# A change to a kernel

A Trainium2 kernel in raw Bass for eight cores. Each change is traced through the code before it is run; then its result is given, and at the end why.

## The inputs

From the reference program:

~~~python
kernel_name = 'mk_seq_postln_d1_jaxref_4096_18357c'
def setup_inputs(seed: int = 0):
    np.random.seed(seed)
    _w = jnp.asarray
    def _L0_attn_setup():
        import jax, jax.numpy as jnp
        import numpy as np
        NUM_HEADS = 32
        NUM_KV_HEADS = 8
        HEAD_DIM = 128
        HIDDEN = 4096
        BLOCK_SIZE = 16
        NUM_BLOCKS = 512
        BLOCKS_PER_REQ = 256
        B, S = (1, 2048)
        ROPE_BASE = 10000.0
        def _rope_cos_sin(seq_len, dim, dtype):
            inv_freq = 1.0 / ROPE_BASE ** (jnp.arange(0, dim, 2, dtype=jnp.float32) / dim)
            t = jnp.arange(seq_len, dtype=jnp.float32)
            freqs = jnp.outer(t, inv_freq)
            emb = jnp.concatenate([freqs, freqs], -1)
            return (jnp.cos(emb).astype(dtype), jnp.sin(emb).astype(dtype))
        def _rotate_half(x):
            d = x.shape[-1] // 2
            return jnp.concatenate([-x[..., d:], x[..., :d]], axis=-1)
        key = jax.random.key(seed)
        ks = jax.random.split(key, 6)
        sc = 0.02
        return {'hidden_states': jax.random.normal(ks[0], (B, S, HIDDEN), jnp.float32), 'k_cache': jax.random.normal(ks[1], (NUM_BLOCKS, NUM_KV_HEADS, BLOCK_SIZE, HEAD_DIM), jnp.float32), 'v_cache': jax.random.normal(ks[2], (NUM_BLOCKS, NUM_KV_HEADS, BLOCK_SIZE, HEAD_DIM), jnp.float32), 'Wq': jax.random.normal(ks[3], (HIDDEN, HIDDEN), jnp.float32) * sc, 'Wo': jax.random.normal(ks[4], (HIDDEN, HIDDEN), jnp.float32) * sc, 'block_table': jax.random.randint(ks[5], (BLOCKS_PER_REQ,), 0, NUM_BLOCKS, jnp.int32)}
    _L0_attn_in = _L0_attn_setup()
    def _L0_ffn_setup():
        import jax, jax.numpy as jnp
        import numpy as np
        UNITS = 4096
        INPUT_SIZE = 4096
        COMPRESSED = INPUT_SIZE * UNITS // 8
        key = jax.random.key(seed)
        k1, k2 = jax.random.split(key)
        x = jax.random.normal(k1, (2, 4096, INPUT_SIZE), dtype=jnp.float32)
        kernel = jax.random.randint(k2, (COMPRESSED,), -1, 2, dtype=jnp.int32).astype(jnp.int8)
        return {'x': x, 'kernel': kernel}
    _L0_ffn_in = _L0_ffn_setup()
    _d = {
        "L0_attn_hidden_states": _L0_attn_in["hidden_states"],
        "L0_attn_k_cache": _L0_attn_in["k_cache"],
        "L0_attn_v_cache": _L0_attn_in["v_cache"],
        "L0_attn_Wq": _L0_attn_in["Wq"],
        "L0_attn_Wo": _L0_attn_in["Wo"],
        "L0_attn_block_table": _L0_attn_in["block_table"],
        "L0_ffn_kernel": _L0_ffn_in["kernel"],
    }
    _x0 = _d["L0_attn_hidden_states"]
    _d["L0_attn_hidden_states"] = jax.random.normal(jax.random.fold_in(jax.random.key(seed), 1), (4, 4096, 4096), dtype=_x0.dtype)
    del _x0
    return _d
~~~

## The kernel

This version passes the check below. Lines that stand in the diff are not repeated here, as marked.

~~~python
import contextlib
import numpy as np
import ml_dtypes
import concourse.bass as bass
import concourse.mybir as mybir
from concourse.bass import IndirectOffsetOnAxis
from concourse.bass_utils import run_bass_kernel_spmd
F32 = mybir.dt.float32
BF16 = mybir.dt.bfloat16
I32 = mybir.dt.int32
I8 = mybir.dt.int8
AF = mybir.ActivationFunctionType
ALU = mybir.AluOpType
NCORES = 8
T = 2048
D = 4096
NH = 32
HD = 128
NKV = 8
NBLK, BS, NSEL = 512, 16, 256
HT = T // 2
NSTEP = 16
NU = 32
UNITS = NSTEP * 4 * NU
NROW = T // 128
NG = 4
NOB = 16
SCALE = float(np.float32(1.0) / np.float32(np.sqrt(np.float32(128.0))))
CSHIFT = 10.0
EPS = 1e-5
SEQ = 4096
_NC_CACHE = None
def _host_tables(core):
    inv_freq = (np.float32(1.0) /
                np.power(np.float32(10000.0),
                         np.arange(0, HD, 2, dtype=np.float32) / np.float32(HD)))
    t = np.arange(SEQ, dtype=np.float32)
    freqs = np.outer(t, inv_freq).astype(np.float32)
    emb = np.concatenate([freqs, freqs], -1)
    cos = np.cos(emb).astype(np.float32)
    sin = np.sin(emb).astype(np.float32)
    off = (core % 2) * T
    cosT = np.ascontiguousarray(cos[off:off + T].T)
    sinT = np.ascontiguousarray(sin[off:off + T].T)
    sinT[64:] = -sinT[64:]
# ... lines 46 to 66 stand in the diff
STAGED = {}
_seen = [0, 0]
for _it, _k in ITEM.items():
    _seen[_k % 2] += 32 if _it[0] == "k" else 16
# ... lines 71 to 104 stand in the diff
    return 24 + 4 * ((row - 12) // 2) + 2 * second + row % 2 + 1
class _Mem:
    pass
SEMS = (
    "d_const", "d_stg0", "d_stg1", "d_tr0", "d_tr1", "d_v0", "d_v1", "d_cs",
    "d_wst0", "d_wst1", "d_wl0", "d_wl1", "d_wos", "d_wb0", "d_wb1", "d_cx0", "d_cx1",
    "d_ct0", "d_ct1", "d_ct2", "d_ct3", "d_z0", "d_z1", "d_xs0", "d_xs1", "d_y0", "d_y1",
# ... lines 112 to 118 stand in the diff
def sync_program(e, m):
    def slot(it):
        return m.stg[ITEM[it] % 2]
    def transpose(it, out):
        e.wait_ge(m.d_stg[ITEM[it] % 2], STAGED[it])
        e.dma_start(out=out, in_=slot(it), transpose=True).then_inc(m.d_tr[ITEM[it] % 2], 16)
    def x_block(i):
        if i == 8:
            e.wait_ge(m.p_a, 64)
        o = (i % 8) * 128
        transpose(("x", i), m.xT.rearrange("p (c t) -> p c t", t=HT)[:, :, o:o + 128])
    def wq_block(n):
        if n >= 2:
            e.wait_ge(m.p_a, 2 * n - 2)
            e.wait_ge(m.d_wst[n % 2], 16 * min(n // 2, 16))
        if n < 32:
            transpose(("wq", n), m.wqT[n % 2].rearrange("p (c o) -> p c o", o=128))
        else:
            e.dma_start(out=m.wqT[n % 2], in_=m.wqTs[n - 32, :, :]).then_inc(m.d_wl[n % 2], 16)
    def wq_store(n):
        e.wait_ge(m.d_tr[ITEM["wq", n] % 2], _moved(("wq", n)))
# ... lines 140 to 146 stand in the diff
            e.wait_ge(m.d_wos, 16 * i)
        transpose(("wo", i), m.wor.rearrange("p (c o) -> p c o", o=128))
    def wo_store(i):
        e.wait_ge(m.d_tr[ITEM["wo", i] % 2], _moved(("wo", i)))
        e.dma_start(out=m.woTs[i, :, :], in_=m.wor).then_inc(m.d_wos, 16)
    def cx_store(hd):
        s, h = divmod(hd, 4)
        head = (s % 8) * 4 + h
        t0 = (s // 8) * HT
        e.wait_ge(m.g_cx, hd + 1)
        e.dma_start(out=m.ctx_s[head, :, t0:t0 + HT], in_=m.ctxn[hd % 2]
                    ).then_inc(m.d_cx[hd % 2], 16)
    def tables(half):
        if half:
            e.wait_ge(m.v_ro, 64)
        t0 = half * HT
        e.dma_start(out=m.cos, in_=m.cos_in[:, t0:t0 + HT]).then_inc(m.d_cs, 16)
        e.dma_start(out=m.sin, in_=m.sin_in[:, t0:t0 + HT]).then_inc(m.d_cs, 16)
    def wo_load(blk):
        if blk < 2:
            e.wait_ge(m.p_a, 128)
        else:
            e.wait_ge(m.p_w, 4 * (blk - 1))
        if blk < NOB:
            e.wait_ge(m.d_wos, 16 * (2 * blk + 2))
        b = blk % NOB
        for h in range(2):
            e.dma_start(out=m.woT[blk % 2][:, h * 4096:(h + 1) * 4096],
                        in_=m.woTs[2 * b + h, :, :]).then_inc(m.d_wb[blk % 2], 16)
    def cx_load(row):
        g, r = divmod(row, 4)
        if g:
            e.wait_ge(m.p_w, ((g - 1) * NOB + NOB - 1) * 4 + r + 1)
        for k in range(2):
            e.wait_ge(m.d_cx[k], 16 * (16 if row < 8 else 32))
        e.dma_start(out=m.ctxT[r].rearrange("p (h t) -> p h t", t=128),
                    in_=m.ctx_s[:, :, row * 128:(row + 1) * 128].rearrange("h d t -> d h t")
                    ).then_inc(m.d_ct[r], 16)
    def x_load(row):
# ... lines 186 to 192 stand in the diff
                    ).then_inc(m.d_z[row % 2], 16)
    def xs_transpose(row):
        e.wait_ge(m.v_fold, row + 1)
        if row >= 2:
            e.wait_ge(m.p_f, 2 * (row - 2) + 2)
        e.dma_start(out=m.xsT[row % 2].rearrange("p (c t) -> p c t", t=128),
                    in_=m.xsb[row % 2], transpose=True).then_inc(m.d_xs[row % 2], 16)
    def y_store(row):
        e.wait_ge(m.v_y, row + 1)
        e.dma_start(out=m.y_out[row * 128:(row + 1) * 128, :], in_=m.z[row % 2]
                    ).then_inc(m.d_y[row % 2], 16)
    e.dma_start(out=m.idx[:, :], in_=m.bt_in.rearrange("(b p) -> p b", p=128),
                allow_slow_non_contiguous=True).then_inc(m.d_const, 16)
    e.dma_start(out=m.ones[:, :], in_=m.ones_c).then_inc(m.d_const, 16)
    e.dma_start(out=m.konst[:, :], in_=m.konst_c).then_inc(m.d_const, 16)
    tables(0)
    for i in range(4):
        x_block(i)
# ... lines 211 to 250 stand in the diff
            for row in range(4):
                cx_load(row)
    wo_store(31)
    cx_store(63)
    for g in range(NG):
        for b in range(NOB):
            if g and b % 3 == 1 and b < 12:
                xs_transpose((g - 1) * 4 + b // 3)
            if g and b % 3 == 1 and 4 <= b <= 13:
                y_store((g - 1) * 4 + b // 3 - 1)
            if b == 14:
                x_load(g * 4)
            if g and b in (2, 5, 8):
                x_load((g - 1) * 4 + b // 3 + 1)
            if g * NOB + b + 2 < NG * NOB:
                wo_load(g * NOB + b + 2)
            if b == NOB - 1 and g + 1 < NG:
                for r in range(4):
                    cx_load((g + 1) * 4 + r)
    for row in (12, 14):
        if row == 14:
            x_load(14)
        x_load(row + 1)
        xs_transpose(row)
        xs_transpose(row + 1)
        y_store(row)
        y_store(row + 1)
    e.wait_ge(m.d_y[0], 16 * 8)
    e.wait_ge(m.d_y[1], 16 * 8)
def gpsimd_program(e, m):
    def stage(it):
        k = ITEM[it]
        kind, i = it
        if k >= 2:
            e.wait_ge(m.d_tr[k % 2], 16 * (k // 2))
        if kind != "k":
            src = {"x": m.x_in, "wq": m.wq_in, "wo": m.wo_in}[kind]
            e.dma_start(out=m.stg[k % 2], in_=src[i * 128:(i + 1) * 128, :]
                        ).then_inc(m.d_stg[k % 2], 16)
            return
        hk = i % NKV
        if i == 0:
            e.wait_ge(m.v_idx, 16)
        for b in range(2):
            e.indirect_dma_start(m.stg[k % 2][:, b * 2048:(b + 1) * 2048], None,
                                 m.kc_in.rearrange("b h r d -> (b h) (r d)"),
                                 IndirectOffsetOnAxis(m.idxh[:, b * 8 + hk:b * 8 + hk + 1], 0)
                                 ).then_inc(m.d_stg[k % 2], 16)
        if i >= 2:
            e.wait_ge(m.p_ctx, 128 * (i - 1))
        for b in range(2):
            e.indirect_dma_start(m.V[i % 2][:, b * 2048:(b + 1) * 2048], None,
                                 m.vc_in.rearrange("b h r d -> (b h) (r d)"),
# ... lines 304 to 344 stand in the diff
        e.dma_start(out=m.fw[:, c * 4096:(c + 1) * 4096],
                    in_=m.fk_in[c * 128:(c + 1) * 128, :]).then_inc(m.d_fk, 16)
def tensor_program(e, m):
    PA = m.PA
    in_bank = {6: None, 7: None}
    sums_in = {6: 0, 7: 0}
# ... lines 351 to 369 stand in the diff
            if sums_in[b]:
                e.wait_ge(m.v_rec, sums_in[b])
            in_bank[b] = a
        mm = e.matmul(bank(b), m.wqT[n % 2][:, c * 128:(c + 1) * 128],
                      m.xT[:, c * HT + tt * 512:c * HT + tt * 512 + 512],
                      start=(c == 0), stop=(c == 31))
# ... lines 376 to 394 stand in the diff
        hd, j = divmod(u, NU)
        if u % 128 == 0:
            e.wait_ge(m.d_v[s % 2], 32 * (s // 2 + 1))
        e.wait_ge(m.a_e, u + 1)
# ... lines 399 to 419 stand in the diff
        blk = g * NOB + b
        if w == 0:
            e.wait_ge(m.a_e, UNITS)
        if r == 0:
            e.wait_ge(m.d_wb[blk % 2], 32 * (blk // 2 + 1))
        if b == 0:
            e.wait_ge(m.d_ct[r], 16 * (g + 1))
        if w >= 4:
            e.wait_ge(m.v_w, w - 3)
        wo = m.woT[blk % 2].rearrange("p (h c o) -> p c h o", h=2, o=128)
        for c in range(NH):
            mm = e.matmul(bank(w % 4, 256), m.ctxT[r][:, c * 128:(c + 1) * 128], wo[:, c, :, :],
                          start=(c == 0), stop=(c == NH - 1))
        mm.then_inc(m.p_w, 1)
    def ffn(row, half):
        if half == 0:
            e.wait_ge(m.d_xs[row % 2], 16 * (row // 2 + 1))
            if row == 0:
                e.wait_ge(m.d_fk, 64)
                e.wait_ge(m.a_cx, 64)
                e.wait_ge(m.v_rec, 128)
        if row or half:
            e.wait_ge(m.v_f, 2 * row + half)
        xs = m.xsT[row % 2]
        for ic in range(4):
            for nn in range(4):
                o = ic * 4096 + half * 2048 + nn * 512
# ... lines 447 to 458 stand in the diff
        if j == 0 and hd:
            context(u - 1)
        elif j == 2:
            context(u - 2)
# ... lines 463 to 473 stand in the diff
            for r in range(4):
                out_tile(g, b, r)
                if g == 0 and b == 0 and r in (1, 2):
                    head_sums(63, r - 1)
                if g and b % 3 == 2 and b <= 11 and r == 1:
                    ffn((g - 1) * 4 + b // 3, 0)
                if g and b % 3 == 0 and 3 <= b <= 12 and r == 0:
                    ffn((g - 1) * 4 + b // 3 - 1, 1)
    for row in (12, 14):
        for k in range(2):
            ffn(row + k, 0)
            ffn(row + k, 1)
def scalar_program(e, m):
    PA = m.PA
    def evacuate(hd):
        e.wait_ge(m.p_ctx, NU * (hd + 1))
        if hd:
            e.wait_ge(m.g_cx, hd)
        e.copy(m.cxf, PA[:, 2048:3072]).then_inc(m.a_cx, 1)
    def deviation(row, second):
        st = m.stat[row % 2]
        e.wait_ge(m.v_p4 if second else m.v_p1, row + 1)
        e.activation(m.attnb[row % 8], m.z[row % 2], AF.Square, st[:, 2:3], 1.0,
                     accum_out=st[:, 3:4]).then_inc(m.a_sq, 1)
        e.wait_ge(m.a_sq, _std(row, second))
        e.activation(st[:, 4:5], st[:, 3:4], AF.Sqrt, m.konst[:, 1:2], 1.0 / D
                     ).then_inc(m.a_std, 1)
    e.wait_ge(m.d_const, 48)
# ... lines 502 to 515 stand in the diff
    evacuate(63)
    for row in range(12):
        deviation(row, 0)
        deviation(row, 1)
    for row in (12, 14):
        deviation(row, 0)
        deviation(row + 1, 0)
        deviation(row, 1)
        deviation(row + 1, 1)
def vector_program(e, m):
# ... lines 526 to 534 stand in the diff
        if a:
            e.wait_ge(m.g_q, a)
# ... lines 537 to 546 stand in the diff
        if hd:
            e.wait_ge(m.g_cx, hd)
        e.reciprocal(m.rcp[:, half * 512:(half + 1) * 512], PA[:, b * 512:b * 512 + 512]
                     ).then_inc(m.v_rec, 1)
    def step():
        nonlocal steps
        steps += 1
        return steps
    def out_tile(g, b, r):
        w = (g * NOB + b) * 4 + r
        row = g * 4 + r
# ... lines 558 to 565 stand in the diff
        st, z = m.stat[row % 2], m.z[row % 2]
        e.wait_ge(m.d_z[row % 2], 16 * (row // 2 + 1))
        e.wait_ge(m.v_w, ((row // 4) * NOB + NOB - 1) * 4 + row % 4 + 1)
        e.scalar_tensor_tensor(z, z, 1.0, m.attnb[row % 8], ALU.mult, ALU.add,
                               accum_out=st[:, 0:1]).then_inc(m.v_l, 1)
        e.wait_ge(m.v_l, step())
        e.tensor_scalar_mul(st[:, 2:3], st[:, 0:1], -1.0 / D).then_inc(m.v_p1, 1)
    def scale_rows(row, second, sem):
        st, z = m.stat[row % 2], m.z[row % 2]
        e.wait_ge(m.a_std, _std(row, second))
        e.reciprocal(st[:, 5:6], st[:, 4:5]).then_inc(m.v_l, 1)
        e.wait_ge(m.v_l, step())
        e.tensor_scalar(z, z, st[:, 2:3], st[:, 5:6], op0=ALU.add, op1=ALU.mult
                        ).then_inc(sem, 1)
    def fold(row):
        z = m.z[row % 2]
        scale_rows(row, 0, m.v_l)
        e.wait_ge(m.v_l, step())
        e.tensor_add(m.f1, z[:, 0:2048], z[:, 2048:4096]).then_inc(m.v_l, 1)
        e.wait_ge(m.v_l, step())
        e.tensor_add(m.f1[:, 0:1024], m.f1[:, 0:1024], m.f1[:, 1024:2048]).then_inc(m.v_l, 1)
        e.wait_ge(m.v_l, step())
        if row >= 2:
            e.wait_ge(m.d_xs[row % 2], 16 * (row // 2))
        e.tensor_add(m.xsb[row % 2], m.f1[:, 0:512], m.f1[:, 512:1024]).then_inc(m.v_fold, 1)
    def add_ffn(row, half):
        st, z = m.stat[row % 2], m.z[row % 2]
        zh = z[:, half * 2048:(half + 1) * 2048]
        e.wait_ge(m.p_f, 2 * row + half + 1)
        e.scalar_tensor_tensor(zh, zh, 1.0, PA[:, 2048:4096], ALU.mult, ALU.add,
                               accum_out=st[:, half:half + 1]).then_inc(m.v_f, 1)
        if half:
            e.wait_ge(m.v_f, 2 * row + 2)
            e.tensor_scalar(st[:, 2:3], st[:, 0:1], st[:, 1:2], -1.0 / D, op0=ALU.add,
                            op1=ALU.mult).then_inc(m.v_p4, 1)
    e.wait_ge(m.d_const, 48)
    for b in range(2):
# ... lines 603 to 641 stand in the diff
                if g == 0 and b == 0 and r in (1, 2):
                    invert(63, r - 1)
                if not g:
                    continue
                row = (g - 1) * 4 + b // 3
                if b % 3 == 1 and r == 0 and 4 <= b <= 13:
                    scale_rows(row - 1, 1, m.v_y)
                if b % 3 == 0 and r == 1 and 3 <= b <= 12:
                    add_ffn(row - 1, 1)
                if b % 3 == 0 and r == 1 and b <= 9:
                    add_rows(row)
                if b % 3 == 1 and r == 0 and b <= 10:
                    fold(row)
                if b % 3 == 2 and r == 2 and b <= 11:
                    add_ffn(row, 0)
    for row in (12, 14):
        add_rows(row)
        add_rows(row + 1)
        fold(row)
        fold(row + 1)
        add_ffn(row, 0)
        add_ffn(row, 1)
        add_ffn(row + 1, 0)
        add_ffn(row + 1, 1)
        scale_rows(row, 1, m.v_y)
        scale_rows(row + 1, 1, m.v_y)
def build_nc():
    nc = bass.Bass("TRN2", target_bir_lowering=False)
    m = _Mem()
    def dram(name, shape, dtype, kind="Internal"):
        return nc.dram_tensor(name, shape, dtype, kind=kind).ap()
    m.x_in = dram("x_in", [T, D], F32, "ExternalInput")
    m.wq_in = dram("wq_in", [D, D], F32, "ExternalInput")
    m.wo_in = dram("wo_in", [D, D], F32, "ExternalInput")
    m.kc_in = dram("kc_in", [NBLK, NKV, BS, HD], F32, "ExternalInput")
    m.vc_in = dram("vc_in", [NBLK, NKV, BS, HD], F32, "ExternalInput")
    m.bt_in = dram("bt_in", [NSEL], I32, "ExternalInput")
    m.fk_in = dram("fk_in", [512, D], I8, "ExternalInput")
    m.cos_in = dram("cos_in", [HD, T], BF16, "ExternalInput")
    m.sin_in = dram("sin_in", [HD, T], BF16, "ExternalInput")
    m.y_out = dram("y_out", [T, D], F32, "ExternalOutput")
    m.wqTs = dram("wqT_s", [32, 128, 4096], BF16)
    m.woTs = dram("woT_s", [32, 128, 4096], BF16)
    m.ctx_s = dram("ctx_s", [NH, HD, T], BF16)
    m.ones_c = nc.inline_tensor(np.ones((128, 128), dtype=np.float32), name="ones_c").ap()
    m.konst_c = nc.inline_tensor(
        np.tile(np.array([[-CSHIFT, EPS, 0.0, 0.0]], dtype=np.float32), (128, 1)),
        name="konst_c").ap()
    base = (nc.sbuf_base + 63) // 64 * 64
# ... lines 691 to 705 stand in the diff
    m.t1 = at("ta", 192512, 512, F32)
    m.t2 = at("tb", 194560, 512, F32)
    m.cos = at("cos", 196608, 1024, BF16)
    m.sin = at("sin", 198656, 1024, BF16)
# ... lines 710 to 717 stand in the diff
    m.xsb = [at(f"xsb{k}", 204800 + 1024 * k, 512, BF16) for k in range(2)]
    m.xsT = [at(f"xsT{k}", 206848 + 1024 * k, 512, BF16) for k in range(2)]
    m.idx = nc.alloc_sbuf_tensor_at("idx", [128, 2], I32, offset=base + 208896)
    m.idxh = nc.alloc_sbuf_tensor_at("idxh", [128, 16], I32, offset=base + 208960)
    m.ones = nc.alloc_sbuf_tensor_at("ones", [128, 128], F32, offset=base + 209024)
    m.konst = nc.alloc_sbuf_tensor_at("konst", [128, 4], F32, offset=base + 209536)
    m.stat = [nc.alloc_sbuf_tensor_at(f"stat{k}", [128, 8], F32, offset=base + 209600 + 32 * k)
              for k in range(2)]
    m.PA = nc.alloc_psum_tensor("PA", [128, 4096], F32)
    with contextlib.ExitStack() as es:
        s = {name: es.enter_context(nc.semaphore(name)) for name in SEMS}
        m.d_const, m.d_cs, m.d_wos, m.d_fk = s["d_const"], s["d_cs"], s["d_wos"], s["d_fk"]
        m.d_stg = [s["d_stg0"], s["d_stg1"]]
        m.d_tr = [s["d_tr0"], s["d_tr1"]]
        m.d_v = [s["d_v0"], s["d_v1"]]
        m.d_wst = [s["d_wst0"], s["d_wst1"]]
        m.d_wl = [s["d_wl0"], s["d_wl1"]]
        m.d_wb = [s["d_wb0"], s["d_wb1"]]
        m.d_cx = [s["d_cx0"], s["d_cx1"]]
        m.d_ct = [s["d_ct0"], s["d_ct1"], s["d_ct2"], s["d_ct3"]]
        m.d_z = [s["d_z0"], s["d_z1"]]
        m.d_xs = [s["d_xs0"], s["d_xs1"]]
        m.d_y = [s["d_y0"], s["d_y1"]]
# ... lines 741 to 747 stand in the diff
        with nc.Block() as block:
            @block.sync
            def _(e):
                sync_program(e, m)
            @block.gpsimd
            def _(e):
                gpsimd_program(e, m)
            @block.tensor
            def _(e):
                tensor_program(e, m)
            @block.vector
            def _(e):
                vector_program(e, m)
            @block.scalar
            def _(e):
                scalar_program(e, m)
    return nc
def _get_nc():
    global _NC_CACHE
    if _NC_CACHE is None:
        _NC_CACHE = build_nc()
    return _NC_CACHE
def kernel(L0_attn_hidden_states, L0_attn_k_cache, L0_attn_v_cache,
           L0_attn_Wq, L0_attn_Wo, L0_attn_block_table, L0_ffn_kernel):
    x = np.ascontiguousarray(np.asarray(L0_attn_hidden_states, dtype=np.float32)
                             .reshape(16384, D))
    wq = np.ascontiguousarray(np.asarray(L0_attn_Wq, dtype=np.float32))
    wo = np.ascontiguousarray(np.asarray(L0_attn_Wo, dtype=np.float32))
    kc = np.ascontiguousarray(np.asarray(L0_attn_k_cache, dtype=np.float32))
    vc = np.ascontiguousarray(np.asarray(L0_attn_v_cache, dtype=np.float32))
    bt = np.ascontiguousarray(np.asarray(L0_attn_block_table, dtype=np.int32))
    fk = np.ascontiguousarray(np.asarray(L0_ffn_kernel, dtype=np.int8).reshape(512, D))
    nc = _get_nc()
    in_maps = []
    for c in range(NCORES):
        cosT, sinT = _host_tables(c)
        in_maps.append({
            "x_in": np.ascontiguousarray(x[c * T:(c + 1) * T]),
            "wq_in": wq, "wo_in": wo, "kc_in": kc, "vc_in": vc,
            "bt_in": bt, "fk_in": fk,
            "cos_in": cosT, "sin_in": sinT,
        })
    res = run_bass_kernel_spmd(nc, in_maps, core_ids=list(range(NCORES)))
    out = np.concatenate([np.asarray(r["y_out"]) for r in res.results], axis=0)
    return out.reshape(4, 4096, 4096)
if __name__ == "__main__":
    build_nc()
    print("build ok")
~~~

## The check

Each version is built for the chip and then run in the instruction-level simulator with its race detector on. The run must end, and the outputs must be finite and agree with the reference within bounds. A version can fail by a data race, a semaphore race, a deadlock, NaN or inf, wrong values, a read of memory that it has not written, or a refusal by the build. The simulator fills memory that was never written with NaN and refuses most reads of bytes that still belong to an earlier tile.

## Change 1, to the kernel above

~~~diff
--- before.py
+++ after.py
@@ -46,21 +46,27 @@
     return cosT.astype(ml_dtypes.bfloat16), sinT.astype(ml_dtypes.bfloat16)
 def _staged_order():
     pro = ([("x", i) for i in range(4)] + [("wq", 0)] + [("x", i) for i in range(4, 8)]
-           + [("wq", 1), ("k", 0), ("wq", 2), ("wq", 3), ("wq", 4)])
-    heads = []
-    for hd in range(64):
-        one = []
-        if hd + 5 < 32:
-            one.append((3, ("wq", hd + 5)))
-        if hd == 28:
-            one += [(1 + 6 * i, ("x", 8 + i)) for i in range(6)]
-        if hd == 29:
-            one += [(5, ("x", 14)), (11, ("x", 15))]
-        if hd >= 32:
-            one.append((3, ("wo", hd - 32)))
+           + [("wq", 1), ("k", 0), ("wq", 2)])
+    heads = [[] for _ in range(64)]
+    heads[0] = [(3, ("wq", 3)), (12, ("wq", 4))]
+    heads[1] = [(1, ("k", 1)), (24, ("wq", 5))]
+    heads[2] = [(0, ("wq", 6)), (12, ("wq", 7))]
+    heads[3] = [(0, ("wq", 8)), (22, ("wq", 9))]
+    for hd in range(4, 27):
+        if hd % 4 == 1:
+            heads[hd].append((12, ("k", hd // 4 + 1)))
+            continue
+        if hd % 4 == 2:
+            heads[hd].append((12, ("wq", hd + 5)))
+        if hd + 6 < 32:
+            heads[hd].append((24 if hd % 4 == 2 else 12, ("wq", hd + 6)))
+    heads[28] = [(16, ("x", 8)), (24, ("x", 9))]
+    heads[29] = [(10, ("x", 10)), (18, ("x", 11)), (26, ("x", 12))]
+    heads[30] = [(2, ("x", 13)), (10, ("x", 14)), (18, ("x", 15)), (28, ("k", 8))]
+    for hd in range(32, 64):
+        heads[hd].append((3, ("wo", hd - 32)))
         if hd % 4 == 1 and hd // 4 + 1 < NSTEP:
-            one.append((17, ("k", hd // 4 + 1)))
-        heads.append(one)
+            heads[hd].append((17, ("k", hd // 4 + 1)))
     return pro, heads
 PRO, HEADS = _staged_order()
 ITEM = {it: k for k, it in enumerate(PRO + [it for one in HEADS for _, it in one])}
@@ -71,34 +77,32 @@
     STAGED[_it] = _seen[_k % 2]
 def _moved(it):
     return 16 * (ITEM[it] // 2 + 1)
-def _proj(s, slot):
-    if s == NSTEP - 1:
-        return 256
-    if s == 7:
-        return max(0, (slot - 47) * 256 // 80)
-    if slot < 0:
-        return 0
-    hd, j = divmod(slot, 32)
-    return 64 * hd + (2, 6, 6)[j] if j < 3 else 64 * hd + 2 * (j + 1)
+def _proj(u):
+    if u >= 0 and u % NU == 1:
+        u += 1
+    if u < 992:
+        return min(2048, 96 + 2 * (u + 1) + min(96, max(0, u - 31)))
+    if u < 1024:
+        return 2048 + 3 * (u - 991)
+    return min(4096, 2144 + 2 * (u - 1023))
 ROTATE = {}
-for _s in range(NSTEP - 1):
-    for _slot in range(128):
-        for _t in range(_proj(_s, _slot - 1) // 32, _proj(_s, _slot) // 32):
-            ROTATE.setdefault(_s * 128 + _slot + 1, []).append((_s + 1) * 8 + _t)
-VSUM = [j for j in range(2, NU) if j % 4 != 3]
-NV = len(VSUM) + 1
-NP = 7
-def _v_took(u):
-    j = u % NU
-    return NV * (u // NU) + VSUM.index({0: 2, 1: 5}.get(j, j)) + 1
-def _g_took(u):
-    j = u % NU
-    return NP * (u // NU) + max(j - 7, 0) // 4 + 1
+for _u in range(UNITS):
+    for _t in range(_proj(_u - 1) // 32, _proj(_u) // 32):
+        ROTATE.setdefault(_u + 1, []).append(_t)
+GG = 3
+NV = 7
+NP = 10
+TAKEN = (1, 1, 6, 7, 8, 9, 10)
+def _free(u):
+    hd, j = divmod(u, NU)
+    g = j // 4
+    if g == GG:
+        return "g_acc", NP * hd + 2 + j - 4 * GG
+    return "v_acc", NV * hd + g + (g < GG)
 def _sum_bank(hd, half):
     if hd == 63:
         return 7 - half
-    u = (hd + 1) * NU + (5, 9)[half]
-    return 7 - (_proj(u // 128, u % 128 - 1) // 32) % 2
+    return 7 - (_proj((hd + 1) * NU + (9, 11)[half] - 1) // 32) % 2
 def _std(row, second):
     if row < 12:
         return 2 * row + second + 1
@@ -112,7 +116,7 @@
     "d_fk",
     "p_a", "p_s", "p_ctx", "p_sum", "p_w", "p_f",
     "a_e", "a_cx", "a_sq", "a_std",
-    "v_idx", "v_ro", "v_acc", "v_m", "v_rec", "v_w", "v_l", "v_p1", "v_fold", "v_f", "v_p4",
+    "v_idx", "v_ro", "v_acc", "v_rec", "v_w", "v_l", "v_p1", "v_fold", "v_f", "v_p4",
     "v_y",
     "g_q", "g_acc", "g_cx",
 )
@@ -140,7 +144,7 @@
         e.dma_start(out=m.wqTs[n, :, :], in_=m.wqT[n % 2]).then_inc(m.d_wst[n % 2], 16)
     def k_block(s):
         if s >= 2:
-            e.wait_ge(m.p_s, 128 * (s - 1) + 1)
+            e.wait_ge(m.p_s, 128 * (s - 1))
         transpose(("k", s), m.K[s % 2].rearrange("p (c q) -> p c q", q=128))
     def wo_block(i):
         if i:
@@ -186,7 +190,8 @@
         if row < 2:
             e.wait_ge(m.p_sum, 128)
             e.wait_ge(m.g_cx, 64)
-            e.wait_ge(m.d_cx[1], 16 * 32)
+            for k in range(2):
+                e.wait_ge(m.d_cx[k], 16 * 32)
         else:
             e.wait_ge(m.d_y[row % 2], 16 * (row // 2))
         e.dma_start(out=m.z[row % 2], in_=m.x_in[row * 128:(row + 1) * 128, :]
@@ -211,40 +216,51 @@
     wq_block(0)
     for i in range(4, 8):
         x_block(i)
-    wq_store(0)
     wq_block(1)
     k_block(0)
+    wq_block(2)
+    wq_store(0)
     wq_store(1)
-    wq_block(2)
     wq_store(2)
-    wq_block(3)
-    wq_store(3)
-    wq_block(4)
     for hd in range(64):
-        if hd + 4 < 32:
-            wq_store(hd + 4)
+        if hd < 28 and hd != 2:
+            n = hd + 3 if hd == 0 else hd + 3 if hd == 1 else hd + 4
+            wq_block(n)
+            wq_store(n)
+        if hd == 2:
+            wq_block(5)
+            wq_store(5)
+        if hd in (28, 29):
+            wq_block(hd + 4)
+        if hd == 32:
+            wq_block(34)
         if hd == 29:
-            x_block(14)
-            cx_store(28)
-            x_block(15)
-            k_block(8)
-        if hd + 5 < 64:
-            wq_block(hd + 5)
-        if hd == 28:
-            tables(1)
             for i in range(8, 11):
                 x_block(i)
-        if hd and hd != 29:
+            tables(1)
+        if hd == 30:
+            x_block(12)
+            x_block(13)
+        if hd:
             cx_store(hd - 1)
-        if hd == 28:
-            for i in range(11, 14):
-                x_block(i)
+        if hd == 2:
+            wq_block(6)
+            wq_store(6)
+        if hd == 29:
+            x_block(11)
+        if hd == 30:
+            x_block(14)
+            x_block(15)
+        if 32 <= hd < 61:
+            wq_block(hd + 3)
+        if hd == 30:
+            k_block(8)
+        elif hd % 4 == 1 and hd // 4 + 1 < NSTEP and hd != 29:
+            k_block(hd // 4 + 1)
         if hd >= 32:
             if hd > 32:
                 wo_store(hd - 33)
             wo_block(hd - 32)
-        if hd % 4 == 1 and hd // 4 + 1 < NSTEP and hd != 29:
-            k_block(hd // 4 + 1)
         if hd == 62:
             wo_load(0)
             wo_load(1)
@@ -304,41 +320,59 @@
                                  IndirectOffsetOnAxis(m.idxh[:, b * 8 + hk:b * 8 + hk + 1], 0)
                                  ).then_inc(m.d_v[i % 2], 16)
     def rotated(a):
-        s, i = divmod(a, 8)
-        o = (i // 2) * HT + (i % 2) * 512
+        n, tt = divmod(a, 2)
+        o = (n % 4) * HT + tt * 512
+        if n >= 4 and tt == 0:
+            e.wait_ge(m.p_s, NU * (n - 3))
         e.wait_ge(m.v_ro, a + 1)
-        e.tensor_add(m.qT[s % 2][:, o:o + 512], m.t1, m.t2).then_inc(m.g_q, 1)
+        e.tensor_add(m.qT[:, o:o + 512], m.t1, m.t2).then_inc(m.g_q, 1)
     def normalized(hd):
         e.wait_ge(m.a_cx, hd + 1)
         e.wait_ge(m.v_rec, 2 * (hd + 1))
         if hd >= 2:
             e.wait_ge(m.d_cx[hd % 2], 16 * (hd // 2))
         e.tensor_mul(m.ctxn[hd % 2], m.cxf, m.rcp).then_inc(m.g_cx, 1)
+    def first_parts(hd):
+        if hd:
+            e.wait_ge(m.p_sum, 2 * hd)
+        e.wait_ge(m.v_acc, NV * hd + 2)
+        e.tensor_add(m.acc, m.part[NV * hd % 3], m.part[(NV * hd + 1) % 3]).then_inc(m.g_acc, 1)
+    def part(hd, k):
+        e.wait_ge(m.v_acc, NV * hd + k + 1)
+        e.wait_ge(m.g_acc, NP * hd + TAKEN[k] - 1)
+        e.tensor_add(m.acc, m.acc, m.part[(NV * hd + k) % 3]).then_inc(m.g_acc, 1)
+    def chunk(u):
+        hd, j = divmod(u, NU)
+        e.wait_ge(m.a_e, u + 1)
+        e.wait_ge(m.g_acc, NP * hd + 1 + j - 4 * GG)
+        e.tensor_add(m.acc, m.acc, m.E[u % 12]).then_inc(m.g_acc, 1)
     for it in PRO[:10]:
         stage(it)
     for a in range(2):
         rotated(a)
     for it in PRO[10:]:
         stage(it)
-    for a in range(2, 8):
-        rotated(a)
+    rotated(2)
     for u in range(UNITS):
         hd, j = divmod(u, NU)
         for slot, it in HEADS[hd]:
             if slot == j:
                 stage(it)
+        if hd and j == 1:
+            part(hd - 1, 6)
         for a in ROTATE.get(u, ()):
             rotated(a)
-        if j == 13 and hd:
+        if j == 11:
+            first_parts(hd)
+        if j // 4 == GG:
+            chunk(u)
+        if j == 17:
+            part(hd, 2)
+        if hd and j == 21:
             normalized(hd - 1)
-        if j % 4 == 3 and j >= 7:
-            e.wait_ge(m.a_e, u + 1)
-            if j == 7:
-                e.wait_ge(m.v_m, hd)
-                e.tensor_add(m.accg, m.E[(u - 4) % 8], m.E[u % 8]).then_inc(m.g_acc, 1)
-            else:
-                e.wait_ge(m.g_acc, _g_took(u) - 1)
-                e.tensor_add(m.accg, m.accg, m.E[u % 8]).then_inc(m.g_acc, 1)
+        if j in (24, 27, 30):
+            part(hd, j // 3 - 5)
+    part(63, 6)
     normalized(63)
     e.wait_ge(m.p_ctx, UNITS)
     for c in range(4):
@@ -351,19 +385,19 @@
     sums = 0
     def bank(b, n=512):
         return PA[:, b * 512:b * 512 + n]
-    def project(s, k):
-        i, c = divmod(k, 32)
-        h, tt = divmod(i, 2)
-        a, n = s * 8 + i, s * 4 + h
-        b = 6 + i % 2
+    def project(k):
+        a, c = divmod(k, 32)
+        n, tt = divmod(a, 2)
+        b = 6 + a % 2
         if c == 0:
             if tt == 0:
                 if n < 32:
                     e.wait_ge(m.d_tr[ITEM["wq", n] % 2], _moved(("wq", n)))
                 else:
                     e.wait_ge(m.d_wl[n % 2], 16 * ((n - 32) // 2 + 1))
-            if s % 8 == 0 and h == 0:
-                for x in range(s + tt * 4, s + tt * 4 + 4):
+            if n % 32 == 0:
+                x0 = n // 4 + tt * 4
+                for x in range(x0, x0 + 4):
                     e.wait_ge(m.d_tr[ITEM["x", x] % 2], _moved(("x", x)))
             if a >= 2:
                 e.wait_ge(m.v_ro, a - 1)
@@ -376,19 +410,19 @@
         if c == 31:
             mm.then_inc(m.p_a, 1)
     def scores(u):
-        s, slot = divmod(u, 128)
-        h, j = divmod(slot, NU)
-        if slot == 0:
+        s = u // 128
+        hd, j = divmod(u, NU)
+        if u % 128 == 0:
             e.wait_ge(m.d_tr[ITEM["k", s] % 2], _moved(("k", s)))
         if j == 0:
-            e.wait_ge(m.g_q, s * 8 + 2 * h + 2)
+            e.wait_ge(m.g_q, 2 * hd + 2)
         if u >= 2:
             e.wait_ge(m.a_e, u - 1)
         kc = m.K[s % 2][:, j * 128:(j + 1) * 128]
         b = (u % 2) * 2
-        q = m.qT[s % 2]
-        e.matmul(bank(b), kc, q[:, h * HT:h * HT + 512], start=True, stop=True)
-        e.matmul(bank(b + 1), kc, q[:, h * HT + 512:(h + 1) * HT], start=True, stop=True
+        q = m.qT[:, (hd % 4) * HT:(hd % 4 + 1) * HT]
+        e.matmul(bank(b), kc, q[:, 0:512], start=True, stop=True)
+        e.matmul(bank(b + 1), kc, q[:, 512:HT], start=True, stop=True
                  ).then_inc(m.p_s, 1)
     def context(u):
         s = u // 128
@@ -399,21 +433,21 @@
         if j == 0 and hd:
             e.wait_ge(m.a_cx, hd)
         vc = m.V[s % 2][:, j * 128:(j + 1) * 128]
-        E = m.E[u % 8]
+        E = m.E[u % 12]
         e.matmul(bank(4), vc, E[:, 0:512], start=(j == 0), stop=(j == 31))
         e.matmul(bank(5), vc, E[:, 512:1024], start=(j == 0), stop=(j == 31)
                  ).then_inc(m.p_ctx, 1)
     def head_sums(hd, half):
         nonlocal sums
         b = _sum_bank(hd, half)
-        e.wait_ge(m.v_m, hd + 1)
+        e.wait_ge(m.g_acc, NP * (hd + 1))
         if in_bank[b] is not None:
             e.wait_ge(m.v_ro, in_bank[b] + 1)
         if sums_in[b]:
             e.wait_ge(m.v_rec, sums_in[b])
         sums += 1
         sums_in[b] = sums
-        e.matmul(bank(b), m.ones[:, :], m.acc0[hd % 2][:, half * 512:(half + 1) * 512],
+        e.matmul(bank(b), m.ones[:, :], m.acc[:, half * 512:(half + 1) * 512],
                  start=True, stop=True).then_inc(m.p_sum, 1)
     def out_tile(g, b, r):
         w = (g * NOB + b) * 4 + r
@@ -447,12 +481,11 @@
                 mm = e.matmul(bank(4 + nn), xs[:, ic * 128:(ic + 1) * 128], m.fw[:, o:o + 512],
                               start=(ic == 0), stop=(ic == 3))
         mm.then_inc(m.p_f, 1)
-    for k in range(256):
-        project(0, k)
+    for k in range(_proj(-1)):
+        project(k)
     e.wait_ge(m.d_const, 48)
     scores(0)
     for u in range(UNITS):
-        s, slot = divmod(u, 128)
         hd, j = divmod(u, NU)
         if u + 1 < UNITS:
             scores(u + 1)
@@ -463,11 +496,10 @@
             context(u - 1)
         elif j >= 3:
             context(u - 1)
-        if hd and j in (5, 9):
-            head_sums(hd - 1, j // 9)
-        if s + 1 < NSTEP:
-            for k in range(_proj(s, slot - 1), _proj(s, slot)):
-                project(s + 1, k)
+        if hd and j in (9, 11):
+            head_sums(hd - 1, j // 11)
+        for k in range(_proj(u - 1), _proj(u)):
+            project(k)
     context(UNITS - 1)
     for g in range(NG):
         for b in range(NOB):
@@ -502,14 +534,15 @@
     for u in range(UNITS):
         hd, j = divmod(u, NU)
         e.wait_ge(m.p_s, u + 1)
-        if u >= 8:
-            e.wait_ge(m.p_ctx, u - 7)
-            if j % 4 == 3:
-                e.wait_ge(m.g_acc, _g_took(u - 8))
+        if u >= 12:
+            e.wait_ge(m.p_ctx, u - 11)
+            taker, count = _free(u - 12)
+            if taker == "g_acc":
+                e.wait_ge(m.g_acc, count)
             else:
-                e.wait_ge(m.v_acc, _v_took(u - 8))
+                e.wait_ge(m.v_acc, count)
         b = (u % 2) * 1024
-        e.activation(m.E[u % 8], PA[:, b:b + 1024], AF.Exp, m.konst[:, 0:1], SCALE
+        e.activation(m.E[u % 12], PA[:, b:b + 1024], AF.Exp, m.konst[:, 0:1], SCALE
                      ).then_inc(m.a_e, 1)
         if j == 1 and hd:
             evacuate(hd - 1)
@@ -526,9 +559,8 @@
     PA = m.PA
     steps = 0
     def rotate(a):
-        i = a % 8
-        b = 6 + i % 2
-        t0 = (i % 2) * 512
+        b = 6 + a % 2
+        t0 = (a % 2) * 512
         ps = PA[:, b * 512:b * 512 + 512]
         e.wait_ge(m.d_cs, 32 * (a // 64 + 1))
         e.wait_ge(m.p_a, a + 1)
@@ -537,10 +569,15 @@
         e.tensor_mul(m.t1[0:64, :], ps[64:128, :], m.sin[64:128, t0:t0 + 512])
         e.tensor_mul(m.t1[64:128, :], ps[0:64, :], m.sin[0:64, t0:t0 + 512])
         e.tensor_mul(m.t2, ps, m.cos[:, t0:t0 + 512]).then_inc(m.v_ro, 1)
-    def whole(hd):
-        e.wait_ge(m.v_acc, NV * (hd + 1))
-        e.wait_ge(m.g_acc, NP * (hd + 1))
-        e.tensor_add(m.acc0[hd % 2], m.acc0[hd % 2], m.accg).then_inc(m.v_m, 1)
+    def reduce(hd, g):
+        q = NV * hd + g - (g > GG)
+        G = hd * 8 + g
+        if q >= 3:
+            h3, k3 = divmod(q - 3, NV)
+            e.wait_ge(m.g_acc, NP * h3 + TAKEN[k3])
+        e.wait_ge(m.a_e, 4 * G + 4)
+        e.tensor_reduce(m.part[q % 3], m.E4[G % 3].rearrange("p (k t) -> p t k", k=4),
+                        mybir.AxisListType.X, ALU.add).then_inc(m.v_acc, 1)
     def invert(hd, half):
         b = _sum_bank(hd, half)
         e.wait_ge(m.p_sum, 2 * hd + half + 1)
@@ -558,8 +595,6 @@
         e.wait_ge(m.p_w, w + 1)
         if b == 0 and row >= 8:
             e.wait_ge(m.a_std, _std(row - 8, 1))
-        if w == 4 * NOB:
-            e.wait_ge(m.g_acc, NP * 64)
         e.tensor_copy(m.attnb[row % 8][:, b * 256:(b + 1) * 256],
                       PA[:, (w % 4) * 512:(w % 4) * 512 + 256]).then_inc(m.v_w, 1)
     def add_rows(row):
@@ -603,39 +638,20 @@
         for hk in range(NKV):
             e.tensor_scalar(m.idxh[:, b * 8 + hk:b * 8 + hk + 1], m.idx[:, b:b + 1], 8, hk,
                             op0=ALU.mult, op1=ALU.add).then_inc(m.v_idx, 1)
-    for a in range(8):
+    for a in range(3):
         rotate(a)
     for u in range(UNITS):
         hd, j = divmod(u, NU)
-        if j in VSUM:
-            v = _v_took(u)
-            E = m.E[u % 8]
-            acc = m.acc0[hd % 2] if j % 2 == 0 else m.acc1
-            e.wait_ge(m.a_e, u + 1)
-            if j == 2:
-                if hd >= 2:
-                    e.wait_ge(m.p_sum, 2 * (hd - 1))
-                e.tensor_add(acc, m.E[(u - 2) % 8], E).then_inc(m.v_acc, 1)
-            elif j == 5:
-                e.tensor_add(acc, m.E[(u - 4) % 8], E).then_inc(m.v_acc, 1)
-            else:
-                back = _v_took(u - 2 if j % 2 == 0 else u - 4)
-                e.wait_ge(m.v_acc, back)
-                e.tensor_add(acc, acc, E).then_inc(m.v_acc, 1)
-            if j == 30:
-                e.wait_ge(m.v_acc, v)
-                e.tensor_add(acc, acc, m.acc1).then_inc(m.v_acc, 1)
-        if hd and j == 2:
-            whole(hd - 1)
+        if j % 4 == 3 and j // 4 != GG:
+            reduce(hd, j // 4)
+        if hd and j in (7, 11):
+            invert(hd - 1, j // 11)
         for a in ROTATE.get(u, ()):
             rotate(a)
-        if hd and j in (6, 10):
-            invert(hd - 1, j // 10)
-    whole(63)
     for g in range(NG):
         for b in range(NOB):
             for r in range(4):
-                if g == 0 and b == 0 and r == 0:
+                if g == 1 and b == 0 and r == 0:
                     for k in range(2):
                         e.wait_ge(m.d_tr[k], 16 * ((len(ITEM) + 1 - k) // 2))
                 out_tile(g, b, r)
@@ -691,15 +707,15 @@
     def at(name, off, cols, dtype):
         return nc.alloc_sbuf_tensor_at(name, [128, cols], dtype, offset=base + off)[:, :]
     m.xT = at("xT", 0, 32768, BF16)
-    m.qT = [at(f"qT{k}", 65536 + 8192 * k, 4096, BF16) for k in range(2)]
-    m.K = [at(f"K{k}", 81920 + 8192 * k, 4096, BF16) for k in range(2)]
-    m.V = [at(f"V{k}", 98304 + 8192 * k, 4096, BF16) for k in range(2)]
-    m.wqT = [at(f"wqT{k}", 114688 + 8192 * k, 4096, BF16) for k in range(2)]
-    m.stg = [at(f"stg{k}", 131072 + 8192 * k, 4096, BF16) for k in range(2)]
-    m.E = [at(f"E{k}", 147456 + 2048 * k, 1024, BF16) for k in range(8)]
-    m.acc0 = [at(f"accv{k}", 163840 + 4096 * k, 1024, F32) for k in range(2)]
-    m.acc1 = at("accw", 172032, 1024, F32)
-    m.accg = at("accg", 176128, 1024, F32)
+    m.qT = at("qT", 65536, 4096, BF16)
+    m.E = [at(f"E{k}", 73728 + 2048 * k, 1024, BF16) for k in range(12)]
+    m.E4 = [at(f"Eg{k}", 73728 + 8192 * k, 4096, BF16) for k in range(3)]
+    m.K = [at(f"K{k}", 98304 + 8192 * k, 4096, BF16) for k in range(2)]
+    m.V = [at(f"V{k}", 114688 + 8192 * k, 4096, BF16) for k in range(2)]
+    m.wqT = [at(f"wqT{k}", 131072 + 8192 * k, 4096, BF16) for k in range(2)]
+    m.stg = [at(f"stg{k}", 147456 + 8192 * k, 4096, BF16) for k in range(2)]
+    m.part = [at(f"part{k}", 163840 + 4096 * k, 1024, F32) for k in range(3)]
+    m.acc = at("acc", 176128, 1024, F32)
     m.rcp = at("rcp", 180224, 1024, F32)
     m.cxf = at("cxf", 184320, 1024, F32)
     m.ctxn = [at(f"ctxn{k}", 188416 + 2048 * k, 1024, BF16) for k in range(2)]
@@ -710,8 +726,8 @@
     m.wor = at("wor", 200704, 4096, BF16)
     m.woT = [at(f"woT{k}", 16384 * k, 8192, BF16) for k in range(2)]
     m.ctxT = [at(f"ctxT{k}", 32768 + 8192 * k, 4096, BF16) for k in range(4)]
-    m.fw = at("fw", 81920, 16384, BF16)
-    m.attnb = [at(f"attnb{k}", (65536 if k < 2 else 98304) + 8192 * k, 4096, BF16)
+    m.fw = at("fw", 98304, 16384, BF16)
+    m.attnb = [at(f"attnb{k}", (65536 if k < 4 else 98304) + 8192 * k, 4096, BF16)
                for k in range(8)]
     m.z = [at(f"z{k}", 163840 + 16384 * k, 4096, F32) for k in range(2)]
     m.f1 = at("fold", 196608, 2048, F32)
@@ -741,7 +757,7 @@
         m.p_a, m.p_s, m.p_ctx = s["p_a"], s["p_s"], s["p_ctx"]
         m.p_sum, m.p_w, m.p_f = s["p_sum"], s["p_w"], s["p_f"]
         m.a_e, m.a_cx, m.a_sq, m.a_std = s["a_e"], s["a_cx"], s["a_sq"], s["a_std"]
-        m.v_idx, m.v_ro, m.v_acc, m.v_m = s["v_idx"], s["v_ro"], s["v_acc"], s["v_m"]
+        m.v_idx, m.v_ro, m.v_acc = s["v_idx"], s["v_ro"], s["v_acc"]
         m.v_rec, m.v_w, m.v_l, m.v_p1 = s["v_rec"], s["v_w"], s["v_l"], s["v_p1"]
         m.v_fold, m.v_f, m.v_p4, m.v_y = s["v_fold"], s["v_f"], s["v_p4"], s["v_y"]
         m.g_q, m.g_acc, m.g_cx = s["g_q"], s["g_acc"], s["g_cx"]
~~~

### Trace

1. The diff in order.
- `_staged_order`: new prologue (x0-7, wq0-2, k0) and new slots for wq, k and x8-15.
- `_proj(u)` is now global; `ROTATE`, `NV=7`, `NP=10`, `TAKEN` and `_free` are new; `_sum_bank` uses j 9 and 11.
- `v_m` is removed from SEMS.
- sync: `k_block` wait, `x_load` waits on both d_cx, new block and store order.
- gpsimd: one qT, with `first_parts`, `part`, `chunk` and moved `normalized`.
- tensor: `project(k)`, scores, E[u % 12], `head_sums` reads `m.acc`.
- scalar: 12 E slots.
- vector: `reduce` into three parts; invert at j 7 and 11, now placed ahead of rotate; the g_acc wait in `out_tile` is gone; the d_tr wait moves to g=1.
- Memory: E, E4, K, V, wqT, stg, part, acc, fw and attnb move.

2. Staging counts. The items are still 16 x, 32 wq, 16 k and 32 wo, 96 in all. wq: the prologue has 0-2, head 0 has 3 and 4, head 1 has 5, head 2 has 6 and 7, head 3 has 8 and 9. Head 4 gives 10; head 5 gives k2; head 6 gives 11 and 12. Head 26 gives 31, and its slot 24 would be wq 32, which `hd + 6 < 32` excludes. Nothing is lost.

3. Projection count. `_proj(-1)` = 96, so a = 0, 1, 2 precede the loop, matching `for a in range(3): rotate(a)` and gpsimd's 2 plus 1. From u=127 it is 192+2(u+1), it reaches 2048 at u=927, stays flat to 991, and reaches 4096 at u=1999. Head h needs 64h+64 projections before scores(32h), issued at iteration 32h-1. h=1: `_proj(30)` = 158 against 128. h=32: `_proj(1022)` = 2141 against 2112. h=40: 2654 against 2624. All suffice.

4. Does the single qT get overwritten early? `e.wait_ge(m.p_s, NU * (n - 3))` for head n waits for every score of head n-4, which used the same quarter. n=4 waits for 32. The tt=1 half follows on the same queue after that wait. This holds.

5. E slots. Scalar at u=12 waits `p_ctx` 1 and `_free(0)` = v_acc 1, the first reduce. u=24 waits g_acc 2, the first chunk. u=28 asks for `_free(16)`, g=4, v_acc 4, which is reduce index 3. u=2047 asks for `_free(2035)`, j=19, v_acc 441+4. Each names the reader of the old slot. E4[G % 3] covers slots 4(G%3) to 4(G%3)+3, the same bytes as E[u % 12] for u=4G..4G+3, written before `a_e` 4G+4.

6. Part slots. g_acc in a head: first_parts 1, chunks 2-5, part 2 is 6, parts 3, 4 and 5 are 7, 8 and 9, part 6 is 10 at j=1 of the next head. `TAKEN` agrees. reduce index 5 at j=27 waits for 6, which gpsimd reaches at j=17. The first reduce of head 1 waits for 8, gpsimd j=27. There is no cycle here.

7. Accumulator reuse. `first_parts(hd)` waits `p_sum` 2*hd, so both sum matmuls have read acc. Those matmuls wait for `g_acc` NP*(hd+1), which gpsimd reaches at j=1. The gpsimd side is ordered.

8. The vector order changed: in each iteration it is reduce, then invert at j 7 and 11, then the ROTATE entries. invert waits for `p_sum` 2*hd+half+1, which PE increments in iterations 9 and 11 of the next head. PE's head_sums in turn waits `m.v_ro, in_bank[b] + 1`. Can the rotation it needs stand behind that invert? In the steady state crossings of 32 fall at u+1 divisible by 16, so keys are j=0 and 16, ahead of or well after the inverts. The ramp `min(96, max(0, u-31))` in heads 1 to 3 has other crossings.

9. Head 1 by hand. `_proj(31)` = 96+64+0 = 160, so a=4 has key 32. For u=41: 96+84+10 = 190. For u=42: 96+86+11 = 193. Neither has u%32 == 1. Hence `range(190//32, 193//32)` = range(5, 6), and a=5 goes under key 43, which is head 1, j=11.

10. The first sum. At PE iteration 41, `_sum_bank(0, 0)` uses `_proj(40)` = 96+82+9 = 187, 187//32 = 5, bank 6. in_bank[6] is 4, so it needs v_ro 5, from rotate(4) at vector iteration 32. It proceeds, and invert(0,0) at vector iteration 39 is released. In iteration 42 PE projects k=190, 191 and 192: a=5 ends in bank 7 and a=6 begins in bank 6. The a=6 start waits v_ro 5 and v_rec 1, both reachable.

11. The second sum. PE iteration 43 issues head_sums(0,1) ahead of its projects. `_sum_bank(0, 1)` uses `_proj(42)` = 193, 193//32 = 6, bank 7. in_bank[7] = 5, so PE waits `v_ro` 6. v_ro counts one per rotate, so 6 is rotate(5).

12. The vector queue at iteration 43: reduce(1,2), then `if hd and j in (7, 11): invert(hd - 1, j // 11)`, that is invert(0,1), waiting `p_sum` 2. Only after it comes `for a in ROTATE.get(u, ())`, with rotate(5). p_sum 2 is the completion of head_sums(0,1), which stands behind v_ro 6. Vector waits for PE and PE waits for rotate(5), behind the vector's wait. No other instruction increments p_sum or v_ro. The cycle is closed whatever the timing. rotate(5) has no earlier entry: the prologue rotates only 0, 1, 2, a=3 has key 16 and a=4 key 32.

13. Are earlier steps able to stop or race first? The prologue's transposes use wqT[0] for n=0 and n=2; wq_block(2) waits `p_a` 2 and d_wst[0] 16, but wq_store(0) is issued after wq_block(2) in the sync order. `e.wait_ge(m.d_wst[n % 2], 16 * min(n // 2, 16))` with n=2 asks for 16, and only wq_store(0) supplies the first 16. In the printed order, `wq_block(2)` precedes `wq_store(0)` on the same sync queue. That is a self-block already in the prologue, unless hidden lines alter it; `wq_block` and `wq_store` are printed, and every d_wst increment comes from wq_store. PE then never gets wq 2 for a=4 (k=128 on), so the run stops there even before iteration 43. The same class of failure, earlier.

14. Remaining places. attnb[0..3] cover qT and E after the last context; PE order, a_e UNITS and vector order close this. fw covers K and V and is loaded after p_ctx UNITS. attnb[4..7] cover wqT and stg, guarded by the d_tr waits at g=1. z over part, acc and rcp is guarded by p_sum 128, g_cx 64 and both d_cx. attnb[7] ends at 163840, the start of part. No race appears in the stretch before the hang.

15. Weighing. Two certain cycles are found: the sync queue waits for d_wst[0] before issuing the store that raises it, and vector and PE wait on each other at u=43. Both give a hang, the sync one first. Nothing met earlier is a refusal or a race. The forecast is a deadlock.

Verdict before the run: it deadlocks (chance of passing: 3 in 100).

### Result

The version read memory that it had not written, or went out of bounds.

~~~text
RuntimeError: Attempt to read data for sbuf tensor Eg0_57 (id: 20) accessed memory that's potentially conflicting with
  - E0_45 (line 708, 
~~~

## Trying a fix

The message, cut after "(line 708, ", says a read through `Eg0` touches memory that conflicts with `E0`. `E0` to `E3` at 73728 to 81919 and `Eg0` at 73728, 4096 bf16 columns, are separate allocations over the same bytes. `e.activation(m.E[u % 12]` writes the first; the added `reduce` reads `m.E4[0]` at u=3, so it reads another tensor's live data. The added `m.E4` allocation set this off. One owner is needed: allocate each group and make the twelve `E` slots slices of it; scalar, PE and gpsimd uses then stay unchanged. Steps 13 and 12 found two later cycles: `wq_block(2)` before `wq_store(0)`, not needed by PE until u=16, and `invert` before `rotate` at u=43. The latter recurs at 75, 107 and 1003. Both orders must change too.

~~~diff
--- before.py
+++ after.py
@@ -219,6 +219,6 @@
     wq_block(1)
     k_block(0)
+    wq_store(0)
     wq_block(2)
-    wq_store(0)
     wq_store(1)
     wq_store(2)
@@ -645,8 +645,8 @@
         if j % 4 == 3 and j // 4 != GG:
             reduce(hd, j // 4)
+        for a in ROTATE.get(u, ()):
+            rotate(a)
         if hd and j in (7, 11):
             invert(hd - 1, j // 11)
-        for a in ROTATE.get(u, ()):
-            rotate(a)
     for g in range(NG):
         for b in range(NOB):
@@ -709,6 +709,6 @@
     m.xT = at("xT", 0, 32768, BF16)
     m.qT = at("qT", 65536, 4096, BF16)
-    m.E = [at(f"E{k}", 73728 + 2048 * k, 1024, BF16) for k in range(12)]
     m.E4 = [at(f"Eg{k}", 73728 + 8192 * k, 4096, BF16) for k in range(3)]
+    m.E = [m.E4[k // 4][:, (k % 4) * 1024:(k % 4 + 1) * 1024] for k in range(12)]
     m.K = [at(f"K{k}", 98304 + 8192 * k, 4096, BF16) for k in range(2)]
     m.V = [at(f"V{k}", 114688 + 8192 * k, 4096, BF16) for k in range(2)]
~~~

Writer and reader now name one tensor, at unchanged addresses. The first `d_wst[0]` increment is issued before the wait for it, and rotations keyed at j=11 precede the inverse whose sum needs them. Their projections end at PE j=10 and need only the earlier inverse at j=7. The swapped transposes of k and wq use different staging slots. The residual risk is a race or a further queue cycle beyond u=3, which the run never reached; a pass is more likely than not. Chance of passing: 77 in 100.

The patched version failed with a data race.

~~~text
RaceCondition: Single-core race (core 0)
WRITE(attnb1_77) without proper synchronization with prior op READ(Eg0_45) which is DVE instruction #973, but this WRITE is only synchronized with DVE instructions through #971.
Prior Instruction I-32925 : DVE TensorReduce out=[dt.float32@part2_58_set:[[1024, 128], [1, 1024]]] in=[dt.bfloat16@Eg0_45_set:[[4096, 128], [1, 1024], [1024, 4]]] op=AluOpType.add axis=AxisListType.X  update:S[v_acc]++1
Current Instruction I-32932 : DVE TensorCopy out=[dt.bfloat16@attnb1_77_set:[[4096, 128], [1, 256]]] in=[dt.float32@PA_set+512:[[4096, 128], [1, 256]]]  update:S[v_w]++1
~~~

### A second try, on top of the first

The first try removed the `E0`/`Eg0` conflict, and the run got past both queue cycles; another fault shows. `attnb1` starts at 65536 + 8192 = 73728, the bytes of `Eg0`. The prior read is G=510, `reduce(63, 6)`: 510 % 3 is 0, and q=446 writes `part2`. The current write is the `tensor_copy` for w=1. Both are DVE instructions, but the copy is synchronised only through #971, and the read is #973: no wait between them covers its `v_acc` increment. Change 1 moved E under `attnb[1]` to `attnb[3]` and dropped the vector's tail wait. `attnb2` has no such gap behind `reduce(63, 7)` on `Eg1`: its first write, at r=2, comes after `invert(63, 0)`, whose `p_sum` wait stands behind every reduce. One wait for all NV * 64 = 448 counts before the first copy covers all three; the `g_acc` waits in `reduce` already cover head 63's gpsimd chunks.

~~~diff
--- before.py
+++ after.py
@@ -652,4 +652,6 @@
         for b in range(NOB):
             for r in range(4):
+                if g == 0 and b == 0 and r == 0:
+                    e.wait_ge(m.v_acc, NV * 64)
                 if g == 1 and b == 0 and r == 0:
                     for k in range(2):
~~~

`reduce` runs seven times per head for 64 heads, so 448 is exactly the final `v_acc`, and every increment is already queued before the wait: it cannot deadlock. It orders all DVE reads of E before every attnb write. The PE reads are ordered through `p_w`. The remaining risk is another reuse in the tail, such as `attnb[4]` to `attnb[7]` over wqT and stg, whose printed waits appear complete. Chance of passing: 86 in 100.

The patched version passed the check.

The run confirms the patched version as a whole; it was not run on a chip. The patch cures the faults. Neither queue reorder was run alone, so neither is proven separately. The new wait holds even the w=0 copy, which writes over qT. One statement needs correcting. Projections ending at PE j=10 do not "need only the earlier inverse at j=7": at u=42, k=191 ends a=5, and `v_rec` 1 gates only k=192.

## Why change 1 failed

The deciding rule is the check's own: it refuses most reads of bytes that were last written under another overlapping tensor, even when address and order are right. Before the change every reader of a slot used the same `m.E` tensor that scalar wrote. On a chip this read would return the intended values: an operand is an address and a pattern, and `a_e` 4 orders the writes first. The same version's two hangs are separate and would stop a chip.

The run showed a second rule: for the detector, queue order does not order a DVE write behind an earlier DVE read; a wait on that read's count does. Before the change `whole(63)` waited for `v_acc` at `NV * 64` ahead of the first `out_tile`, and its removal took that order away.

The trace in hindsight. Step 5 is right as far as it goes, but stopped short. It closed on "the same bytes as E[u % 12]", which settles address and order, and never asked under which name the bytes were written. The two `at(...)` lines with different names, and the check's sentence on bytes of an earlier tile, showed the refusal at u=3. Step 13 found a real self-block and placed it rightly ahead of the cycle at u=43. PE passes u=3 without wq 2, so the refusal comes before both, and step 15 says wrongly that nothing met earlier is a refusal.

Both hangs hold on recount, though neither was run. The patched version has neither: `wq_store(0)` precedes `wq_block(2)`, and `rotate` now precedes `invert`.

Step 14 let "vector order" close attnb over E, which was wrong: the first try's run reported that race. `invert(63, 0)` comes only after the write at r=1, so it could not have supplied the order.

To carry over. When a change adds a wider view of existing buffers, check that it is a slice of one allocation, since this checker refuses most reads through a second overlapping tensor whose bytes were last written under the first. When ranking a hang against another fault, count how far each engine gets before it blocks. When a change moves buffers or removes a helper, look for the wait that ordered their reuse, on the same engine too.
